# A change to a kernel

A Trainium2 kernel in raw Bass. Each change is traced through the code before it is run; then its result is given, and at the end why.

## The inputs

From the reference program:

~~~python
kernel_name = 'mk_flamingo_gated_d4_seqx_r4_9e7516'
~~~

The reference program's inputs, by name, type and shape:

~~~text
x: float32 [8, 112, 1024]
ctx_4096: float32 [8, 375, 1024]
g_xattn: float32 [4]
g_ffn: float32 [4]
L0_xattn_Wq: float32 [1536, 1024]
L0_xattn_Wk: float32 [384, 1024]
L0_xattn_Wv: float32 [384, 1024]
L0_xattn_Wo: float32 [1024, 1536]
L0_ffn_qweight: int8 [1024, 1024]
L0_ffn_wparams: float32 [1024]
L0_ffn_bias: float32 [1024]
L1_xattn_Wq: float32 [1024, 1024]
L1_xattn_bq: float32 [1024]
L1_xattn_Wk: float32 [1024, 1024]
L1_xattn_bk: float32 [1024]
L1_ffn_Wq: float32 [64, 1024]
L1_ffn_Wr: float32 [48, 64]
L1_ffn_aux_keys: float32 [256, 64]
L1_ffn_aux_values: float32 [256, 1024]
L1_ffn_Wvd: float32 [64, 1024]
L1_ffn_Wvu: float32 [1024, 64]
L1_ffn_Wu1: float32 [256, 1024]
L1_ffn_bu1: float32 [256]
L1_ffn_Wu2: float32 [1, 256]
L1_ffn_bu2: float32 [1]
L1_ffn_gate_w1: float32 []
L1_ffn_gate_bias: float32 []
L1_ffn_log_rel: float32 [256]
L2_xattn_Wq: float32 [1024, 1024]
L2_xattn_Wk: float32 [1024, 256]
L2_xattn_Wv: float32 [1024, 256]
L2_xattn_Wo: float32 [1024, 1024]
L2_ffn_w_gate_up: float32 [8192, 1024]
L2_ffn_w_down: float32 [1024, 4096]
L3_xattn_affine_w: float32 [16]
L3_xattn_affine_b: float32 [1]
L3_ffn_gate_w: float32 [8, 1024]
L3_ffn_lora_A: float32 [8, 64, 1024]
L3_ffn_lora_B: float32 [8, 1024, 64]
~~~

## The kernel

This version passes the check below. Parts that the changes do not touch are left out, as marked.

~~~python
from contextlib import ExitStack
import concourse.bass as bass
from concourse import mybir
F32 = mybir.dt.float32
BF16 = mybir.dt.bfloat16
FP8 = mybir.dt.float8e4
I8 = mybir.dt.int8
U32 = mybir.dt.uint32
ALU = mybir.AluOpType
ACT = mybir.ActivationFunctionType
AX = mybir.AxisListType.X
B, Q, D = 8, 112, 1024
CTX = 375
# ... lines 14 to 16 left out
CT = 125
CTILES = CTX // CT
# ... lines 19 to 24 left out
        self.full = [ctx.enter_context(nc.semaphore(f"bank_full{k}")) for k in range(8)]
        self.free = [ctx.enter_context(nc.semaphore(f"bank_free{k}")) for k in range(8)]
        self.used = [0] * 8
class Turns:
    def __init__(self, banks, order, rounds):
        self.banks, self.at, self.per = banks, {}, [0] * 8
        for name, k in order:
# ... lines 32 to 36 left out
    def tile(self, name):
        return self.banks.tile[self.at[name][0]]
    def full(self, name):
        return self.banks.full[self.at[name][0]]
    def free(self, name):
        return self.banks.free[self.at[name][0]]
    def count(self, name, turn):
        k, n = self.at[name]
        return turn * self.per[k] + (self.start[k] + n + 1)
# ... lines 46 to 59 left out
class Consts:
    def __init__(self, nc, ctx):
        s = Scope(nc, ctx, "const")
        self.ident = s.sb("ident", [P, P])
# ... lines 64 to 69 left out
def setup(nc, C, banks, g_xattn, g_ffn, masks):
    with ExitStack() as ctx:
# ... lines 72 to 75 left out
        def _(sp):
            sp.dma_start(C.ident[:], masks["ident"]).then_inc(loaded, 16)
# ... lines 78 to 84 left out
        def _(dve):
            dve.wait_ge(loaded, 48)
            dve.tensor_copy(C.identb[:], C.ident[:])
# ... lines 88 to 220 left out
def quantised_ffn(nc, C, banks, gate, x_in, x_out, qweightT, wparams, bias):
    QMAX = 127.0
    with ExitStack() as ctx:
# ... lines 224 to 231 left out
        qT = s_.sb("qT", [P, 2, KC, Q], BF16)
# ... lines 233 to 246 left out
        turns = Turns(banks, [(("T", s), s) for s in range(2)]
                      + [(("y", s, n), 2 + 2 * s + n) for s in range(2) for n in range(2)], PAIRS)
# ... lines 249 to 281 left out
        def _(pe):
            pe.wait_ge(w_cast, 2)
            with pe.Fori(0, PAIRS) as p:
# ... lines 285 to 292 left out
                for s in range(2):
                    pe.wait_ge(qT_ready, p * 2 + (s + 1))
                    for n in range(2):
                        t = ("y", s, n)
                        pe.wait_ge(turns.free(t), turns.count(t, p))
                        for k in range(KC):
                            mm = pe.matmul(turns.tile(t)[0:Q, :], qT[:, s, k, :], w[:, k, n * 512:(n + 1) * 512],
# ... lines 300 to 302 left out
        def _(act):
# ... lines 304 to 307 left out
            def pair(p, last):
                for s in range(2):
# ... lines 310 to 312 left out
                    act.copy(qT[:, s, :, :], o[:, 0:KC * Q].rearrange("p (k q) -> p k q", k=KC)).then_inc(turns.free(t), 1)
# ... lines 314 to 346 left out
def turn_rows(pe, C, turns, src, name, s, p, n=2):
    for h in range(n):
        t = (name, s, h)
        pe.wait_ge(turns.free(t), turns.count(t, p))
        for k in range(4):
            c = (4 * h + k) * P
            mm = pe.transpose(turns.tile(t)[:, k * Q:(k + 1) * Q], src[:, c:c + P], C.ident[0:Q, 0:Q])
        mm.then_inc(turns.full(t), 1)
def copy_turned(act, turns, dst, name, s, p, ready, n=2):
# ... lines 356 to 361 left out
def project(pe, turns, lhsT, w, name, s, p, n=2):
# ... lines 363 to 369 left out
def plain_attention(nc, C, banks, gate, x_in, x_out, A, nearest):
    SCALE = float(D) ** -0.5
    with ExitStack() as ctx:
# ... lines 373 to 376 left out
        zT, qT, tT = (s_.sb(n, [P, 2, KC, Q]) for n in ("zT", "qT", "tT"))
        q, t_ = s_.sb("q", [Q, 2, D]), z
        cT, cN = s_.sb("ctxT", [P, 2, KC, CTX]), s_.sb("ctx", [CT, 2, CTILES, D])
        pr, pT = s_.sb("probs", [Q, 2, CTX]), s_.sb("probsT", [CT, 2, CTILES, Q])
# ... lines 381 to 394 left out
        order = []
        for st, b0, n in (("zT", 0, 2), ("q", 2, 2), ("qT", 0, 2), ("t", 2, 2), ("tT", 0, 2), ("S", 2, 1), ("pT", 3, 1),
                          ("o", 0, 2)):
            order += [((st, s, h), 4 * s + b0 + h) for s in range(2) for h in range(n)]
        turns = Turns(banks, order, PAIRS)
# ... lines 400 to 409 left out
        def _(pool):
            pool.dma_start(bq[:], rows(A["L1_xattn_bq"], Q)).then_inc(b_loaded, 16)
            pool.dma_start(bk[:], A["L1_xattn_bk"]).then_inc(b_loaded, 16)
            with pool.Fori(0, PAIRS) as p:
                for s in range(2):
                    points.load(pool, p * 2 + s, s)
                for s in range(2):
                    pool.wait_ge(ctx_free[s], p + 1)
                    pool.dma_start(cT[:, s], A["ctxT"][p * 2 + s].rearrange("(k p) n -> p k n", p=P)).then_inc(ctx_loaded[s], 16)
                    pool.dma_start(cN[:, s], A["ctx_4096"][p * 2 + s].rearrange("(t p) n -> p t n", p=CT)).then_inc(ctx_loaded[s], 16)
        @block.tensor
        def _(pe):
            pe.wait_ge(wq_loaded, 16)
            with pe.Fori(0, PAIRS) as p:
# ... lines 424 to 429 left out
                for s in range(2):
                    pe.wait_ge(q_ready, p * 2 + (s + 1))
                    turn_rows(pe, C, turns, q[:, s], "qT", s, p)
                pe.wait_ge(wk_loaded, 16)
                pe.wait_ge(b_loaded, 32)
                for s in range(2):
                    pe.wait_ge(qT_ready, p * 2 + (s + 1))
                    project(pe, turns, qT[:, s], wk, "t", s, p)
# ... lines 438 to 440 left out
                for s in range(2):
                    t = ("S", s, 0)
# ... lines 443 to 445 left out
                    for k in range(KC):
                        pe.matmul(turns.tile(t)[0:Q, 0:CTX], tT[:, s, k, :], cT[:, s, k, :], start=(k == 0), stop=(k == KC - 1))
                    for k in range(KC):
                        mm = pe.matmul(turns.tile(t)[0:Q, 400:401], qT[:, s, k, :], bk[:, k:k + 1], start=(k == 0),
                                       stop=(k == KC - 1))
                    mm.then_inc(turns.full(t), 1)
                for s in range(2):
                    t = ("pT", s, 0)
                    pe.wait_ge(probs_ready, p * 2 + (s + 1))
                    pe.wait_ge(turns.free(t), turns.count(t, p))
                    for k in range(CTILES):
                        mm = pe.transpose(turns.tile(t)[0:CT, k * Q:(k + 1) * Q], pr[:, s, k * CT:(k + 1) * CT], C.ident[0:Q, 0:Q])
                    mm.then_inc(turns.full(t), 1)
                for s in range(2):
                    pe.wait_ge(pT_ready, p * 2 + (s + 1))
                    for h in range(2):
                        t = ("o", s, h)
                        pe.wait_ge(turns.free(t), turns.count(t, p))
                        for k in range(CTILES):
                            mm = pe.matmul(turns.tile(t)[0:Q, :], pT[:, s, k, :], cN[:, s, k, h * 512:(h + 1) * 512],
                                           start=(k == 0), stop=(k == CTILES - 1))
                        mm.then_inc(turns.full(t), 1)
        @block.scalar
        def _(act):
            for s in range(2):
                norm.root(act, s, s)
            def pair(p, last):
# ... lines 473 to 476 left out
                for s in range(2):
                    copy_turned(act, turns, qT[:, s], "qT", s, p, qT_ready)
# ... lines 479 to 483 left out
                for s in range(2):
                    t = ("S", s, 0)
                    act.wait_ge(max_ready, p * 2 + (s + 1))
                    act.activation(pr[:, s, :], turns.tile(t)[0:Q, 0:CTX], ACT.Exp, bias=nmax[:, s, :], scale=SCALE,
# ... lines 488 to 497 left out
        def _(dve):
# ... lines 499 to 503 left out
            def pair(p, last):
                for s in range(2):
                    points.begin(dve, p * 2 + s, s, p)
                for s in range(2):
                    for i in range(2 - s):
                        points.sort(dve, p * 2, 0, 2 * s + i)
                    for h in range(2):
                        t = ("q", s, h)
                        c = slice(h * 512, (h + 1) * 512)
# ... lines 513 to 523 left out
                for s in range(2):
                    t = ("S", s, 0)
                    dve.wait_ge(turns.full(t), turns.count(t, p))
                    dve.tensor_copy(qbk[:, s, :], turns.tile(t)[0:Q, 400:401])
                    dve.tensor_reduce(nmax[:, s, :], turns.tile(t)[0:Q, 0:CTX], AX, ALU.max, negate=True)
# ... lines 529 to 532 left out
                for s in range(2):
                    t = ("pT", s, 0)
# ... lines 535 to 537 left out
                    dve.tensor_copy(pT[:, s, :, :], turns.tile(t)[0:CT, 0:CTILES * Q].rearrange("p (k q) -> p k q", q=Q))\
# ... lines 539 to 544 left out
                for s in range(2):
                    dve.wait_ge(x_loaded[s], p * 16 + 16)
                    for h in range(2):
                        t = ("o", s, h)
                        c = slice(h * 512, (h + 1) * 512)
# ... lines 550 to 555 left out
def memory_ffn(nc, C, banks, gate, x_in, x_out, A):
    BOT, RDIM, NSLOT, HU = 64, 48, 256, 256
    TAU_LOW, TAU_HIGH, EARLY_EXIT = 0.5, 2.0, 0.05
    with ExitStack() as ctx:
# ... lines 560 to 591 left out
        turns = Turns(banks, [(("zT", s, h), 2 * s + h) for s in range(2) for h in range(2)]
                      + [("query", 4), ("hid", 5), ("rq", 6), ("learned", 7)]
                      + [(("scores", s), s) for s in range(2)] + [(("wT", s), 2 + s) for s in range(2)] + [("v", 4)]
# ... lines 595 to 618 left out
        def _(pe):
# ... lines 620 to 632 left out
            with pe.Fori(0, PAIRS) as p:
# ... lines 634 to 658 left out
                for s in range(2):
                    t = ("scores", s)
# ... lines 661 to 664 left out
                for s in range(2):
# ... lines 666 to 668 left out
                    for c in range(2):
                        mm = pe.transpose(turns.tile(t)[:, c * Q:(c + 1) * Q], w[:, s, c * P:(c + 1) * P], C.ident[0:Q, 0:Q])
# ... lines 671 to 729 left out
        def _(dve):
# ... lines 731 to 760 left out
            def pair(p, last):
# ... lines 762 to 772 left out
                for s in range(2):
                    t = ("scores", s)
# ... lines 775 to 816 left out
                for s in range(2):
                    for h in range(2):
                        t = ("o", s, h)
                        c = slice(h * 512, (h + 1) * 512)
# ... lines 821 to 825 left out
def experts_ffn(nc, C, banks, gate, x_in, x_out, A):
    NE, RANK = 8, 64
    R = NE * RANK
    with ExitStack() as ctx:
# ... lines 830 to 845 left out
        turns = Turns(banks, [(("zT", s, i), 4 * s + i) for s in range(2) for i in range(2)]
                      + [((n, s), 4 * s + i) for n, i in (("gate", 2), ("h", 3)) for s in range(2)]
                      + [(("hT", s, 0), 4 * s) for s in range(2)]
                      + [(("o", s, i), 4 * s + 1 + i) for s in range(2) for i in range(2)], PAIRS)
# ... lines 850 to 903 left out
        def _(dve):
# ... lines 905 to 907 left out
            def pair(p, last):
# ... lines 909 to 943 left out
                for s in range(2):
                    dve.wait_ge(x_loaded[s], p * 16 + 16)
                    for i in range(2):
                        t = ("o", s, i)
                        c = slice(i * 512, (i + 1) * 512)
# ... lines 949 to 952 left out
def latent_attention(nc, C, banks, gate, x_in, x_out, A, nearest):
    H, KV, HD = 16, 4, 96
    G = H // KV
    S = CTX + Q
    DK, DQ = KV * HD, H * HD
    OC = DQ // P
    SCALE = float(HD) ** -0.5
    KT = [(k * CT, CT) for k in range(CTILES)] + [(CTX, Q)]
    with ExitStack() as ctx:
# ... lines 962 to 965 left out
        hT = s_.sb("hT", [P, KC, S])
        kT, v = s_.sb("kT", [HD, KV, S]), s_.sb("v", [P, 4, DK])
        q, qT = s_.sb("q", [Q, DQ]), s_.sb("qT", [HD, H, Q])
        pr, pT = s_.sb("probs", [Q, 2, S]), s_.sb("probsT", [P, 2, 4, Q])
# ... lines 970 to 982 left out
        groups = ([("v", i) for i in range(CTILES)] + [("zT", 0, i) for i in range(2)] + [("v", 3)]
                  + [("k", i) for i in range(KV)] + [("q", i) for i in range(3)] + [("qT", i) for i in range(4)])
        order = [(g, i % 4) for i, g in enumerate(groups)]
        for h in range(H + 3):
            if h < H:
                order.append((("S", h), 4 + h % 2))
            if 2 <= h < H + 2:
                order.append((("pT", h - 2), 6 + h % 2))
            if h >= 3 and (h - 3) % G == 0:
                order.append((("o", (h - 3) // G), (h - 3) // G % 2))
        order += [(("oT", i), 2 + i % 2) for i in range(3)] + [(("y", i), i) for i in range(2)]
        turns = Turns(banks, order, B)
        block = ctx.enter_context(nc.Block())
        @block.sync
        def _(sp):
            def load_x(b, s):
                sp.dma_start(x[:, s, :], x_in[b]).then_inc(x_loaded[s], 16)
            def load_rest(b):
                sp.wait_ge(hT_free, b + 1)
                sp.dma_start(hT[:, :, 0:CTX], A["ctxT"][b].rearrange("(k p) n -> p k n", p=P)).then_inc(ctx_loaded, 16)
# ... lines 1003 to 1024 left out
        def _(pe):
# ... lines 1026 to 1031 left out
            def sequence(b):
                pe.wait_ge(ctx_loaded, b * 16 + 16)
                for i in range(CTILES):
                    fill(("v", i), b, lambda k: hT[:, k, i * CT:(i + 1) * CT], lambda k: wv[:, k, :], CT, DK, KC)
# ... lines 1036 to 1038 left out
                fill(("v", 3), b, lambda k: hT[:, k, CTX:S], lambda k: wv[:, k, :], Q, DK, KC)
                pe.wait_ge(wk_loaded, 16)
                for i in range(KV):
                    fill(("k", i), b, lambda k: wk[:, k, i * HD:(i + 1) * HD], lambda k: hT[:, k, :], HD, S, KC)
                pe.wait_ge(wq_loaded, 16)
                for i in range(3):
                    fill(("q", i), b, lambda k: hT[:, k, CTX:S], lambda k: wq[:, k, i * 512:(i + 1) * 512], Q, 512, KC)
                for i in range(4):
                    t = ("qT", i)
                    pe.wait_ge(q_ready, b * 3 + min(3, (i * 4 * HD + 4 * HD - 1) // 512 + 1))
                    pe.wait_ge(turns.free(t), turns.count(t, b))
                    for j in range(4):
                        h = 4 * i + j
                        mm = pe.transpose(turns.tile(t)[0:HD, j * Q:(j + 1) * Q], q[:, h * HD:(h + 1) * HD], C.ident[0:Q, 0:Q])
# ... lines 1053 to 1055 left out
                for step in range(H + 3):
                    h = step
                    if h < H:
                        t = ("S", h)
                        pe.wait_ge(qT_ready, b * 4 + (h // 4 + 1))
                        pe.wait_ge(turns.free(t), turns.count(t, b))
                        pe.matmul(turns.tile(t)[0:Q, 0:S], qT[:, h, :], kT[:, h // G, :], start=True, stop=True)\
                          .then_inc(turns.full(t), 1)
                    h = step - 2
                    if 0 <= h < H:
                        t = ("pT", h)
                        pe.wait_ge(probs_ready, b * H + (h + 1))
                        pe.wait_ge(turns.free(t), turns.count(t, b))
                        for k, (c, n) in enumerate(KT):
                            mm = pe.transpose(turns.tile(t)[0:n, k * Q:(k + 1) * Q], pr[:, h % 2, c:c + n], C.ident[0:Q, 0:Q])
                        mm.then_inc(turns.full(t), 1)
                    h = step - 3
                    if h >= 0:
# ... lines 1074 to 1077 left out
                        for k, (c, n) in enumerate(KT):
                            mm = pe.matmul(turns.tile(t)[0:Q, h % G * HD:(h % G + 1) * HD], pT[0:n, h % 2, k, :],
                                           v[0:n, k, h // G * HD:(h // G + 1) * HD], start=(k == 0), stop=(k == len(KT) - 1))
                        mm.then_inc(turns.full(t) if h % G == G - 1 else heads_done, 1)
                for i in range(3):
                    t = ("oT", i)
                    pe.wait_ge(o_ready, b * KV + min(KV, (i * 512 + 511) // (G * HD) + 1))
                    pe.wait_ge(turns.free(t), turns.count(t, b))
                    for j in range(4):
                        c = (4 * i + j) * P
                        mm = pe.transpose(turns.tile(t)[:, j * Q:(j + 1) * Q], o[:, c:c + P], C.ident[0:Q, 0:Q])
# ... lines 1089 to 1096 left out
        def _(act):
            with act.Fori(0, PAIRS) as p:
                for s in range(2):
# ... lines 1100 to 1104 left out
                    for i in range(CTILES):
                        empty(("v", i), v[0:CT, i, :], turns.tile(("v", i))[0:CT, 0:DK])
                        if i == 1:
                            points.squares(act, b, 0, 0)
                    copy_turned(act, turns, hT[:, :, CTX:S], "zT", 0, b, zT_ready)
                    empty(("v", 3), v[0:Q, 3, :], turns.tile(("v", 3))[0:Q, 0:DK])
                    act.drain().then_inc(v_ready, 1)
                    for i in range(KV):
                        empty(("k", i), kT[:, i, :], turns.tile(("k", i))[0:HD, 0:S])
# ... lines 1114 to 1119 left out
                    for i in range(4):
                        empty(("qT", i), qT[:, 4 * i:4 * i + 4, :],
                              turns.tile(("qT", i))[0:HD, 0:4 * Q].rearrange("p (j q) -> p j q", j=4))
                        act.drain().then_inc(qT_ready, 1)
                    for h in range(H):
                        t = ("S", h)
                        act.wait_ge(max_ready, b * H + (h + 1))
                        if h >= 2:
                            act.wait_ge(turns.full(("pT", h - 2)), turns.count(("pT", h - 2), b))
                        act.activation(pr[:, h % 2, :], turns.tile(t)[0:Q, 0:S], ACT.Exp, bias=nmax[:, h:h + 1],
# ... lines 1130 to 1141 left out
                    act.dma_start(x_out[b], x[:, s, :]).then_inc(x_stored[s], 16)
        @block.vector
        def _(dve):
            dve.sem_inc(hT_free, 1)
            points.credits(dve)
            with dve.Fori(0, PAIRS) as p:
                for s in range(2):
                    b = p * 2 + s
                    dve.wait_ge(x_loaded[s], p * 16 + 16)
                    norm.statistics(dve, x[:, s, :], 0)
                    norm.scale(dve, x[:, s, :], z[:], 0, b).then_inc(z_ready, 1)
                    points.begin(dve, b, 0, b)
                    for i in range(5):
                        points.sort(dve, b, 0, i)
                    for step in range(H + 3):
                        h = step
                        if h < H:
                            t = ("S", h)
                            dve.wait_ge(turns.full(t), turns.count(t, b))
                            dve.tensor_reduce(nmax[:, h:h + 1], turns.tile(t)[0:Q, 0:S], AX, ALU.max, negate=True)\
                               .then_inc(max_ready, 1)
                        h = step - 2
                        if 0 <= h < H:
                            t = ("pT", h)
                            dve.wait_ge(turns.full(t), turns.count(t, b))
                            if h >= 2:
                                g = h - 2
                                if g % G == G - 1:
                                    dve.wait_ge(turns.full(("o", g // G)), turns.count(("o", g // G), b))
                                else:
                                    dve.wait_ge(heads_done, b * (H - KV) + (g - g // G + 1))
                            dve.tensor_copy(pT[0:CT, h % 2, 0:3, :], turns.tile(t)[0:CT, 0:3 * Q].rearrange("p (k q) -> p k q", k=3))
                            dve.tensor_copy(pT[0:Q, h % 2, 3, :], turns.tile(t)[0:Q, 3 * Q:4 * Q]).then_inc(turns.free(t), 1)
                            dve.drain().then_inc(pT_ready, 1)
                        h = step - 3
                        if h >= 0 and h % G == G - 1:
                            g = h // G
                            t = ("o", g)
                            dve.reciprocal(rsum[:, g * G:(g + 1) * G], rsum[:, g * G:(g + 1) * G])
                            dve.drain()
                            dve.wait_ge(turns.full(t), turns.count(t, b))
                            dve.tensor_tensor(o[:, g * G * HD:(g + 1) * G * HD].rearrange("q (h d) -> q h d", h=G),
                                              turns.tile(t)[0:Q, 0:G * HD].rearrange("q (h d) -> q h d", h=G),
                                              rsum[:, g * G:(g + 1) * G].unsqueeze(2).broadcast_to([Q, G, HD]), ALU.mult)\
                               .then_inc(turns.free(t), 1)
                            dve.drain().then_inc(o_ready, 1)
def grouped_attention(nc, C, banks, gate, x_in, x_out, A, wall, scales, codes):
    HD, QUADS = 32, 8
    DKV = 256
    SCALE = float(HD) ** -0.5
    with ExitStack() as ctx:
        s_ = Scope(nc, ctx, "grouped")
        wq, wo = s_.sb("wq", [P, KC, D]), s_.sb("wo", [P, KC, D])
        wk, wv = s_.sb("wk", [P, KC, DKV]), s_.sb("wv", [P, KC, DKV])
        x, z = s_.sb("x", [Q, 2, D]), s_.sb("z", [Q, D])
        zT, qT = (s_.sb(n, [P, KC, Q]) for n in ("zT", "qT"))
        oT = zT
        cT = s_.sb("ctxT", [P, 2, KC, CTX])
        kT, v = s_.sb("kT", [P, 2, CTX]), s_.sb("v", [CT, CTILES, DKV])
        pr, pT = s_.sb("probs", [Q, 3, 4, CTX]), s_.sb("probsT", [CT, 2, CTILES, 4, Q])
        q = pr[:, 0].rearrange("q j n -> q (j n)")[:, 0:D]
        nmax, rsum = s_.sb("nmax", [Q, QUADS, 4]), s_.sb("rsum", [Q, QUADS, 4])
        raw, rounded, code = s_.sb("raw", [P, 2, 4 * D]), s_.sb("rounded", [P, 2, D], BF16), s_.sb("code", [P, 2, 4 * D], FP8)
        scale, rscale = s_.sb("scale", [P, 2, 4]), s_.sb("rscale", [P, 2, 4])
        raw_loaded = [s_.sem(f"raw_loaded{i}") for i in range(2)]
        code_stored = [s_.sem(f"code_stored{i}") for i in range(2)]
        raw_free, rounded_ready, code_ready = s_.sem("raw_free"), s_.sem("rounded_ready"), s_.sem("code_ready")
        norm = Norm(s_, 1)
        wkv_loaded, wq_loaded, wo_loaded = s_.sem("wkv_loaded"), s_.sem("wq_loaded"), s_.sem("wo_loaded")
        x_loaded = [s_.sem(f"x_loaded{i}") for i in range(2)]
        x_stored = [s_.sem(f"x_stored{i}") for i in range(2)]
        ctx_loaded = [s_.sem(f"ctx_loaded{i}") for i in range(2)]
        ctx_free = [s_.sem(f"ctx_free{i}") for i in range(2)]
        z_ready, zT_ready, v_ready, q_ready, qT_ready = (
            s_.sem(n) for n in ("z_ready", "zT_ready", "v_ready", "q_ready", "qT_ready"))
        last_ready = s_.sem("last_ready")
        passed = s_.sem("passed")
        max_ready, exp_ready, sum_ready, probs_ready, pT_ready, heads_done, oT_ready, x_done = (
            s_.sem(n) for n in ("max_ready", "exp_ready", "sum_ready", "probs_ready", "pT_ready", "heads_done", "oT_ready", "x_done"))
        order = [(("k", i), i) for i in range(2)] + [(("zT", 0, i), 5 + i) for i in range(2)] + [(("v", 0), 4)]
# ... lines 1222 to 1231 stand in the diff
                order.append((("o", (m - 3) // 4), 7))
        order += [(("y", 0, i), 6 - i) for i in range(2)]
        turns = Turns(banks, order, B)
        block = ctx.enter_context(nc.Block())
        def unit(p, s, n):
            i = 3 * s + n
            return i % 2, p * 3 + i // 2, (p * 4 + (2 * s + n) if n < 2 else p * 2 + (16 + s))
        def every(eng, sequence):
            with eng.Fori(0, PAIRS - 1) as p:
                for s in range(2):
                    sequence(p, s, False)
            for s in range(2):
                sequence(PAIRS - 1, s, s == 1)
        @block.sync
        def _(sp):
            sp.dma_start(wk[:], fold(A["L2_xattn_Wk"])).then_inc(wkv_loaded, 16)
            sp.dma_start(cT[:, 0], A["ctxT"][0].rearrange("(k p) n -> p k n", p=P)).then_inc(ctx_loaded[0], 16)
            sp.dma_start(wv[:], fold(A["L2_xattn_Wv"])).then_inc(wkv_loaded, 16)
            for s in range(2):
                sp.dma_start(x[:, s, :], x_in[s]).then_inc(x_loaded[s], 16)
            sp.dma_start(wq[:], fold(A["L2_xattn_Wq"])).then_inc(wq_loaded, 16)
            sp.dma_start(cT[:, 1], A["ctxT"][1].rearrange("(k p) n -> p k n", p=P)).then_inc(ctx_loaded[1], 16)
            sp.dma_start(wo[:], fold(A["L2_xattn_Wo"])).then_inc(wo_loaded, 16)
            def sequence(p, s, last):
                for n in range(3):
                    slot, turn, u = unit(p, s, n)
                    sp.wait_ge(code_ready, p * 6 + (3 * s + n + 1))
                    sp.dma_start(codes[u], code[:, slot, :].bitcast(U32)).then_inc(code_stored[slot], 16)
                    sp.dma_start(scales[u], scale[:, slot, :]).then_inc(code_stored[slot], 16)
                more = not isinstance(p, int)
                if more:
                    sp.wait_ge(ctx_free[s], p + 1)
                    sp.dma_start(cT[:, s], A["ctxT"][p * 2 + (s + 2)].rearrange("(k p) n -> p k n", p=P)).then_inc(ctx_loaded[s], 16)
                sp.wait_ge(x_done, p * 2 + (s + 1))
                sp.dma_start(x_out[p * 2 + s], x[:, s, :]).then_inc(x_stored[s], 16)
                sp.wait_ge(x_stored[s], p * 16 + 16)
                if more:
                    sp.dma_start(x[:, s, :], x_in[p * 2 + (s + 2)]).then_inc(x_loaded[s], 16)
            every(sp, sequence)
            for i in range(2):
                sp.wait_ge(code_stored[i], 32 * 3 * PAIRS + 32)
        @block.tensor
        def _(pe):
            pe.wait_ge(wkv_loaded, 32)
            def fill(t, b, lhsT, rhs, m, n, chunks):
                pe.wait_ge(turns.free(t), turns.count(t, b))
                for k in range(chunks):
                    mm = pe.matmul(turns.tile(t)[0:m, 0:n], lhsT(k), rhs(k), start=(k == 0), stop=(k == chunks - 1))
                mm.then_inc(turns.full(t), 1)
            def turned(p, s, n, first, last):
                for i in range(first, last):
                    t = ("w", n, i)
                    pe.wait_ge(rounded_ready, (p * 6 + (3 * s + n)) * 4 + (i + 1))
                    pe.wait_ge(turns.free(t), turns.count(t, p * 2 + s))
                    o = turns.tile(t)[:].bitcast(BF16)
                    for k in range(KC):
                        mm = pe.transpose(o[:, k * P:(k + 1) * P], rounded[:, i % 2, k * P:(k + 1) * P], C.identb[:])
                    mm.then_inc(turns.full(t), 1)
            with pe.Fori(0, PAIRS) as p:
                for s in range(2):
                    b = p * 2 + s
                    pe.wait_ge(ctx_loaded[s], p * 16 + 16)
                    for i in range(2):
                        fill(("k", i), b, lambda k: wk[:, k, i * P:(i + 1) * P], lambda k: cT[:, s, k, :], P, CTX, KC)
                    def values(i):
                        fill(("v", i), b, lambda k: cT[:, s, k, i * CT:(i + 1) * CT], lambda k: wv[:, k, :], CT, DKV, KC)
                    pe.wait_ge(z_ready, b + 1)
                    turn_rows(pe, C, turns, z, "zT", 0, b)
                    values(0)
                    turned(p, s, 0, 0, 2)
                    pe.wait_ge(zT_ready, b + 1)
                    pe.wait_ge(wq_loaded, 16)
                    for i in range(2):
                        fill(("q", 0, i), b, lambda k: zT[:, k, :], lambda k: wq[:, k, i * 512:(i + 1) * 512], Q, 512, KC)
                        turned(p, s, i, 2 * (1 - i), 2 * (1 - i) + 2)
                    values(1)
                    turned(p, s, 1, 2, 4)
# ... lines 1309 to 1351 stand in the diff
        @block.scalar
        def _(act):
            for i in range(2):
                act.sem_inc(code_stored[i], 32)
            norm.root(act, 0, 0)
            def sequence(p, s, last):
                b = p * 2 + s
                def coded(n, first, last):
                    slot, turn, _ = unit(p, s, n)
                    if first == 0:
                        act.wait_ge(code_stored[slot], turn * 32 + 32)
                    for i in range(first, last):
                        t = ("w", n, i)
                        act.wait_ge(turns.full(t), turns.count(t, b))
                        act.sem_inc(passed, 1)
                        o = code[:, slot, :].rearrange("p (k i c) -> p k i c", i=4, c=P)[:, :, i, :] if n < 2 else \
                            code[:, slot, i * D:(i + 1) * D].rearrange("p (k c) -> p k c", c=P)
                        act.copy(o, turns.tile(t)[:].bitcast(BF16).rearrange("p (k c) -> p k c", c=P), saturate=False)\
                           .then_inc(turns.free(t), 1)
                    if last == 4:
                        act.drain().then_inc(code_ready, 1)
                def empty(t, dst, src, scale=1.0):
                    act.wait_ge(turns.full(t), turns.count(t, b))
                    act.activation(dst, src, ACT.Copy, scale=scale).then_inc(turns.free(t), 1)
                for i in range(2):
                    empty(("k", i), kT[:, i, :], turns.tile(("k", i))[:, 0:CTX])
                copy_turned(act, turns, zT, "zT", 0, b, zT_ready)
                def values(i):
                    empty(("v", i), v[:, i, :], turns.tile(("v", i))[0:CT, 0:DKV])
                values(0)
                coded(0, 0, 2)
                for i in range(2):
                    empty(("q", 0, i), q[:, i * 512:(i + 1) * 512], turns.tile(("q", 0, i))[0:Q, :], scale=SCALE)
                    if i == 1:
                        act.drain().then_inc(q_ready, 1)
                    coded(i, 2 * (1 - i), 2 * (1 - i) + 2)
                values(1)
                coded(1, 2, 4)
                copy_turned(act, turns, qT, "qT", 0, b, qT_ready)
# ... lines 1391 to 1397 stand in the diff
                    if m >= 2:
                        if m == 5:
                            act.wait_ge(turns.full(("o", 0)), turns.count(("o", 0), b))
                        else:
                            act.wait_ge(heads_done, b * 6 + (m - 1 - (m > 5)))
                    act.activation(pT[:, m % 2, 2, :, :], turns.tile(t)[0:CT, 0:4 * Q].rearrange("p (j q) -> p j q", j=4),
                                   ACT.Copy).then_inc(turns.free(t), 1)
                    act.drain().then_inc(last_ready, 1)
                def outputs(g):
                    empty(("o", g), oT[:, 4 * g:4 * g + 4, :],
                          turns.tile(("o", g))[:, 0:4 * Q].rearrange("p (m q) -> p m q", m=4))
                    act.drain().then_inc(oT_ready, 1)
                for m in range(QUADS + 2):
                    if m < QUADS:
                        for j in range(4):
                            t = ("S", m, j)
                            act.wait_ge(max_ready, (b * QUADS + m) * 4 + (j + 1))
                            if m >= 3 and j == 0:
                                u = ("pT", m - 3, 2)
# ... lines 1417 to 1427 stand in the diff
            every(act, sequence)
        @block.gpsimd
        def _(pool):
            for i in range(2):
                pool.dma_start(raw[:, i], wall[i]).then_inc(raw_loaded[i], 16)
            def sequence(p, s, last):
                b = p * 2 + s
                for n in range(3):
                    after = 3 * s + n + 2
                    if isinstance(p, int) and after >= 6:
                        continue
                    slot, _, u = unit(p + after // 6, after // 3 % 2, after % 3)
                    pool.wait_ge(raw_free, p * 6 + (3 * s + n + 1))
                    pool.dma_start(raw[:, slot], wall[u]).then_inc(raw_loaded[slot], 16)
                for m in range(QUADS):
                    pool.wait_ge(sum_ready, b * QUADS + (m + 1))
                    pool.sem_inc(passed, 1)
                    for j in range(4):
                        pool.tensor_scalar(pr[:, m % 3, j, :], pr[:, m % 3, j, :], rsum[:, m, j:j + 1], 1.0, ALU.mult, ALU.mult)\
                            .then_inc(probs_ready, 1)
            every(pool, sequence)
        @block.vector
        def _(dve):
            def rounding(p, s, n):
                slot, turn, _ = unit(p, s, n)
                m = 4 if n < 2 else 1
                sc, rs = scale[:, slot, 0:m], rscale[:, slot, 0:m]
                dve.wait_ge(raw_loaded[slot], turn * 16 + 16)
                dve.wait_ge(code_stored[slot], turn * 32 + 32)
                dve.tensor_reduce(sc, raw[:, slot, :].rearrange("p (r w) -> p r w", r=m), AX, ALU.max, apply_absolute_value=True)
                dve.drain()
                divide(dve, sc, rs, 7.0)
                dve.tensor_scalar(sc, sc, 1e-8, None, ALU.max)
                dve.drain()
                dve.reciprocal(rs, sc)
                dve.drain()
                for i in range(4):
                    v = raw[:, slot, i * D:(i + 1) * D]
                    dve.tensor_scalar(v, v, rscale[:, slot, i % m:i % m + 1], MAGIC, ALU.mult, ALU.add)
                dve.drain()
                for i in range(4):
                    if i >= 2 or n >= 1:
                        t = ("w", n, i - 2) if i >= 2 else ("w", n - 1, i + 2)
                        dve.wait_ge(turns.full(t), turns.count(t, p * 2 + s))
                    op = dve.tensor_scalar(rounded[:, i % 2, :], raw[:, slot, i * D:(i + 1) * D], MAGIC, 7.0, ALU.subtract, ALU.min)
                    op.then_inc(rounded_ready, 1)
                dve.drain().then_inc(raw_free, 1)
            def normalised(p, s, b):
                dve.wait_ge(x_loaded[s], p * 16 + 16)
                norm.statistics(dve, x[:, s, :], 0)
                norm.scale(dve, x[:, s, :], z[:], 0, b).then_inc(z_ready, 1)
            dve.memset(scale[:], 1.0)
            dve.drain()
            normalised(0, 0, 0)
            def sequence(p, s, last):
                b = p * 2 + s
                for n in range(3):
                    rounding(p, s, n)
                for step in range(QUADS + 2):
                    m = step
                    if m < QUADS:
                        for j in range(4):
                            t = ("S", m, j)
                            dve.wait_ge(turns.full(t), turns.count(t, b))
                            dve.tensor_reduce(nmax[:, m, j:j + 1], turns.tile(t)[0:Q, 0:CTX], AX, ALU.max, negate=True)\
                               .then_inc(max_ready, 1)
                        dve.wait_ge(exp_ready, b * QUADS + (m + 1))
                        dve.reciprocal(rsum[:, m, :], rsum[:, m, :]).then_inc(sum_ready, 1)
                    m = step - 2
                    if m >= 0:
                        if m >= 2:
                            if m == 5:
                                dve.wait_ge(turns.full(("o", 0)), turns.count(("o", 0), b))
                            else:
                                dve.wait_ge(heads_done, b * 6 + (m - 1 - (m > 5)))
                        for k in range(2):
                            t = ("pT", m, k)
                            dve.wait_ge(turns.full(t), turns.count(t, b))
                            dve.tensor_copy(pT[:, m % 2, k, :, :], turns.tile(t)[0:CT, 0:4 * Q].rearrange("p (j q) -> p j q", j=4))\
                               .then_inc(turns.free(t), 1)
# ... lines 1508 to 1510 left out
                for i in range(2):
                    t = ("y", 0, i)
                    c = slice(i * 512, (i + 1) * 512)
# ... lines 1514 to 1518 left out
def hadamard_ffn(nc, C, banks, gate, x_in, x_out, A, scales, codes):
    F, NF, STEPS = 4096, 32, 8
    G = NF // STEPS
    SPLIT = 80
    with ExitStack() as ctx:
# ... lines 1524 to 1532 left out
        qT, hqT = s_.sb("qT", [P, KC, Q], BF16), s_.sb("hqT", [P, NF, Q], BF16)
# ... lines 1534 to 1547 left out
        order = [("xT", 0), ("sx", 1)]
        for j in range(STEPS):
            order += [(("g", j), 2 * (j % 2)), (("u", j), 2 * (j % 2) + 1)]
        ahead = Turns(banks, order, B)
        turns = Turns(banks, [(("h", i), 4 + i % 2) for i in range(8)], B)
# ... lines 1553 to 1590 left out
        def _(pe):
            def entered(b):
# ... lines 1593 to 1601 left out
                pe.matmul(ahead.tile(t)[:, 0:Q], sx[:].broadcast_to([Q, P]), C.ident[0:Q, 0:Q], start=True, stop=True)\
                  .then_inc(ahead.full(t), 1)
            def gate_and_up(b, between=lambda j: None):
                pe.wait_ge(qT_ready, b + 1)
                for j in range(STEPS):
                    between(j)
                    for name, u0 in (("g", 0), ("u", 8)):
# ... lines 1609 to 1611 left out
                        for i in range(G):
                            f = G * j + i
                            for k in range(KC):
                                c = (k * 4 + f % 4) * P
                                mm = pe.matmul(ahead.tile(t)[:, i * Q:(i + 1) * Q], wgu[:, u0 + f // 4, c:c + P], qT[:, k, :],
# ... lines 1617 to 1622 left out
            for i in range(2):
                t = ("sd", i)
                pe.wait_ge(prep.free(t), prep.count(t, 0))
                for u in range(4):
                    mm = pe.matmul(prep.tile(t)[0:Q, u * P:(u + 1) * P], sd[:, 4 * i + u, 0:1].broadcast_to([P, Q]), C.ident[:],
                                   start=True, stop=True)
                mm.then_inc(prep.full(t), 1)
            def turned(b):
                pe.wait_ge(hq_ready, b + 1)
                for i in range(4):
                    t = ("hT", i)
                    pe.wait_ge(behind.free(t), behind.count(t, b))
                    o = behind.tile(t)[:].bitcast(BF16)
                    for c in range(8):
                        mm = pe.transpose(o[:, c * Q:(c + 1) * Q], hq[:, (8 * i + c) * P:(8 * i + c + 1) * P], C.identb[0:Q, 0:Q])
                    mm.then_inc(behind.full(t), 1)
# ... lines 1639 to 1648 left out
            def sequence(b, slot, turn, first, gate_up, quantise):
# ... lines 1650 to 1658 left out
                if not first:
                    turned(b - 1)
# ... lines 1661 to 1666 left out
            turned(B - 1)
# ... lines 1668 to 1670 left out
        def _(act):
            def entered(b):
                act.wait_ge(ahead.full("xT"), ahead.count("xT", b))
                act.copy(qT[:], ahead.tile("xT")[:].bitcast(BF16)[:, 0:KC * Q].rearrange("p (k q) -> p k q", k=KC))\
# ... lines 1675 to 1700 left out
            def turned(b):
                for i in range(4):
                    t = ("hT", i)
                    act.wait_ge(behind.full(t), behind.count(t, b))
                    act.copy(hqT[:, 8 * i:8 * i + 8, :], behind.tile(t)[:].bitcast(BF16)[:, 0:8 * Q].rearrange("p (c q) -> p c q", c=8))\
                       .then_inc(behind.free(t), 1)
                act.drain().then_inc(hqT_ready, 1)
            def sequence(b, slot, turn, first, gate_up, quantise):
# ... lines 1709 to 1716 left out
                if not first:
                    turned(b - 1)
# ... lines 1719 to 1721 left out
            turned(B - 1)
# ... lines 1723 to 1750 left out
        def _(dve):
# ... lines 1752 to 1776 left out
            def step(b, j):
# ... lines 1778 to 1805 left out
            for j in range(STEPS):
                if j == STEPS - 1:
                    statistics(1)
                step(0, j)
            quantised(1)
            dve.wait_ge(sdb_ready, 1)
            def finished(b, slot, turn, i):
# ... lines 1813 to 1815 left out
                c = slice(i * 512, (i + 1) * 512)
# ... lines 1817 to 1824 left out
            def sequence(b, slot, turn, first, gate_up, quantise):
                dve.wait_ge(ha_ready, b + 1)
                dve.sem_inc(sum_ready, 1)
                for k in range(5):
# ... lines 1829 to 1831 left out
                    if gate_up:
                        step(b + 1, k)
# ... lines 1834 to 1839 left out
                if gate_up:
                    step(b + 1, 5)
# ... lines 1842 to 1845 left out
                if gate_up:
                    step(b + 1, 6)
                if quantise:
                    statistics(b + 2)
                if gate_up:
                    step(b + 1, 7)
# ... lines 1852 to 1858 left out
def gather_points(nc, C, banks, gate, x_in, x_out, A, nearest):
    K, R, AR = 16, Q // 16, KC * Q // 16
    U = 2 * K
    with ExitStack() as ctx:
# ... lines 1863 to 1866 left out
        bias, count, eights = s_.sb("bias", [P, 1]), s_.sb("count", [P, 1]), s_.sb("eights", [P, KC])
# ... lines 1868 to 1901 left out
        order = []
        for name, i in steps:
            if name == "spread":
                order += [((name, i, h), 2 * (i % 2) + h) for h in range(2)]
            elif name == "look":
                order.append(((name, i), 4 + i % 2))
            elif name == "back":
                order += [((name, i, h), 6 + h) for h in range(2)]
            else:
                order.append(((name, i), 6 + i % 2))
        turns = Turns(banks, order, PAIRS)
# ... lines 1913 to 1945 left out
        def _(pe):
            pe.wait_ge(wsel_ready, 1)
            with pe.Fori(0, PAIRS) as p:
                for name, i in steps:
# ... lines 1950 to 1978 left out
                    elif name == "turn":
# ... lines 1980 to 1983 left out
                        for j in range(4):
                            mm = pe.transpose(turns.tile(t)[0:AR, j * P:(j + 1) * P], val[:, (4 * i + j) % K].rearrange("p r t -> p (r t)"),
                                              C.ident[:])
                        mm.then_inc(turns.full(t), 1)
                    else:
                        pe.wait_ge(back_loaded, p * 32 + (16 * i + 16))
                        for h in range(2):
                            t = (name, i, h)
                            pe.wait_ge(turns.free(t), turns.count(t, p))
                            for j in range(4):
                                mm = pe.transpose(turns.tile(t)[0:Q, j * P:(j + 1) * P], back[:, i, 4 * h + j, :], C.ident[:])
# ... lines 1995 to 2097 left out
def layout(a):
# ... lines 2099 to 2111 left out
    order = [16 * (m // 4) + 4 * j + m % 4 for m in range(8) for j in range(4)]
    out["L2_xattn_Wq"] = a["L2_xattn_Wq"].reshape(D, 32, 32)[:, order].reshape(D, D)
    out["L2_xattn_Wo"] = a["L2_xattn_Wo"].reshape(32, 32, D)[order].reshape(D, D)
# ... lines 2115 to 2124 left out
    out["ident"] = np.eye(P, dtype=np.float32)
# ... lines 2126 to 2133 left out
        C = Consts(nc, ctx)
# ... lines 2135 to 2171 left out
~~~

## The check

Each version is built for the chip and then run in the instruction-level simulator with its race detector on. The run must end, and the outputs must be finite and agree with the reference within bounds. A version can fail by a data race, a semaphore race, a deadlock, NaN or inf, wrong values, a read of memory that it has not written, or a refusal by the build. The simulator fills memory that was never written with NaN and refuses most reads of bytes that still belong to an earlier tile.

## Change 1, to the kernel above

~~~diff
--- before.py
+++ after.py
@@ -1222,10 +1222,12 @@
         order += [(("w", 0, 0), 3), (("w", 0, 1), 7), (("q", 0, 0), 0), (("w", 0, 2), 3), (("w", 0, 3), 7), (("q", 0, 1), 1)]
         order += [(("w", 1, 0), 3), (("w", 1, 1), 7), (("v", 1), 5), (("w", 1, 2), 6), (("w", 1, 3), 7)]
         order += [(("qT", 0, i), 2 + i) for i in range(2)] + [(("v", 2), 6)]
-        order += [(("w", 2, i), (4, 7, 5, 7)[i]) for i in range(4)]
+        order += [(("w", 2, i), (4, 7)[i]) for i in range(2)]
         for m in range(QUADS + 3):
             if m < QUADS:
                 order += [(("S", m, j), j) for j in range(4)]
+            if m == 0:
+                order += [(("w", 2, i), (0, 0, 5, 7)[i]) for i in range(2, 4)]
             if 2 <= m < QUADS + 2:
                 order += [(("pT", m - 2, k), 4 + k) for k in range(CTILES)]
             if m >= 3 and (m - 3) % 4 == 0:
@@ -1309,43 +1311,49 @@
                     pe.wait_ge(q_ready, b + 1)
                     turn_rows(pe, C, turns, q, "qT", 0, b)
                     values(2)
-                    turned(p, s, 2, 0, 4)
+                    turned(p, s, 2, 0, 2)
                     pe.wait_ge(qT_ready, b + 1)
-                    for step in range(QUADS + 3):
-                        m = step
-                        if m < QUADS:
-                            for j in range(4):
-                                t = ("S", m, j)
-                                r = slice(j * HD, (j + 1) * HD)
-                                pe.wait_ge(turns.free(t), turns.count(t, b))
-                                pe.matmul(turns.tile(t)[0:Q, 0:CTX], qT[r, m, :], kT[r, m // 4, :], start=True, stop=True)\
-                                  .then_inc(turns.full(t), 1)
-                        m = step - 2
-                        if 0 <= m < QUADS:
+                    def scores(m, j):
+                        t = ("S", m, j)
+                        r = slice(j * HD, (j + 1) * HD)
+                        pe.wait_ge(turns.free(t), turns.count(t, b))
+                        pe.matmul(turns.tile(t)[0:Q, 0:CTX], qT[r, m, :], kT[r, m // 4, :], start=True, stop=True)\
+                          .then_inc(turns.full(t), 1)
+                    def transposed(m, k):
+                        if k == 0:
                             pe.wait_ge(probs_ready, (b * QUADS + (m + 1)) * 4)
-                            for k in range(CTILES):
-                                t = ("pT", m, k)
-                                pe.wait_ge(turns.free(t), turns.count(t, b))
-                                for j in range(4):
-                                    mm = pe.transpose(turns.tile(t)[0:CT, j * Q:(j + 1) * Q], pr[:, m % 3, j, k * CT:(k + 1) * CT],
-                                                      C.ident[0:Q, 0:Q])
-                                mm.then_inc(turns.full(t), 1)
-                        m = step - 3
-                        if m >= 0:
-                            t = ("o", m // 4)
+                        t = ("pT", m, k)
+                        pe.wait_ge(turns.free(t), turns.count(t, b))
+                        for j in range(4):
+                            mm = pe.transpose(turns.tile(t)[0:CT, j * Q:(j + 1) * Q], pr[:, m % 3, j, k * CT:(k + 1) * CT],
+                                              C.ident[0:Q, 0:Q])
+                        mm.then_inc(turns.full(t), 1)
+                    def mixed(m, k):
+                        t = ("o", m // 4)
+                        if k == 0:
                             pe.wait_ge(pT_ready, b * QUADS + (m + 1))
                             pe.wait_ge(last_ready, b * QUADS + (m + 1))
                             if m == 0:
                                 pe.wait_ge(v_ready, b + 1)
                             if m % 4 == 0:
                                 pe.wait_ge(turns.free(t), turns.count(t, b))
-                            for k in range(CTILES):
-                                for j in range(4):
-                                    g = 4 * (m // 4) + j
-                                    mm = pe.matmul(turns.tile(t)[j * HD:(j + 1) * HD, (m % 4) * Q:(m % 4 + 1) * Q],
-                                                   v[:, k, g * HD:(g + 1) * HD], pT[:, m % 2, k, j, :],
-                                                   start=(k == 0), stop=(k == CTILES - 1))
+                        for j in range(4):
+                            g = 4 * (m // 4) + j
+                            mm = pe.matmul(turns.tile(t)[j * HD:(j + 1) * HD, (m % 4) * Q:(m % 4 + 1) * Q],
+                                           v[:, k, g * HD:(g + 1) * HD], pT[:, m % 2, k, j, :],
+                                           start=(k == 0), stop=(k == CTILES - 1))
+                        if k == CTILES - 1:
                             mm.then_inc(turns.full(t) if m % 4 == 3 else heads_done, 1)
+                    for m in range(QUADS + 3):
+                        for j in range(4):
+                            if m < QUADS:
+                                scores(m, j)
+                            if m == 0 and j >= 2:
+                                turned(p, s, 2, j, j + 1)
+                            if j < CTILES and 2 <= m < QUADS + 2:
+                                transposed(m - 2, j)
+                            if j < CTILES and m >= 3:
+                                mixed(m - 3, j)
                     pe.wait_ge(oT_ready, b * 2 + 2)
                     pe.wait_ge(wo_loaded, 16)
                     project(pe, turns, oT, wo, "y", 0, b)
@@ -1391,7 +1399,7 @@
                 values(2)
                 act.drain().then_inc(v_ready, 1)
                 act.sem_inc(ctx_free[s], 1)
-                coded(2, 0, 4)
+                coded(2, 0, 2)
                 def last_tile(m):
                     t = ("pT", m, 2)
                     act.wait_ge(turns.full(t), turns.count(t, b))
@@ -1417,11 +1425,13 @@
                                 act.wait_ge(turns.full(u), turns.count(u, b))
                             act.activation(pr[:, m % 3, j, :], turns.tile(t)[0:Q, 0:CTX], ACT.Exp, bias=nmax[:, m, j:j + 1],
                                            accum_out=rsum[:, m, j:j + 1]).then_inc(turns.free(t), 1)
+                            if m == 7 and j == 0:
+                                outputs(0)
                         act.drain().then_inc(exp_ready, 1)
+                    if m == 0:
+                        coded(2, 2, 4)
                     if m >= 2:
                         last_tile(m - 2)
-                    if m == 7:
-                        outputs(0)
                 if not last:
                     norm.root(act, 0, b + 1)
                 outputs(1)
~~~

### Trace

1. Hunks in order.
 - Bank order: `("w", 2, 0)` and `("w", 2, 1)` stay before the scores on banks 4 and 7. `("w", 2, 2)` and `("w", 2, 3)` move after `("S", 0, j)`, on `(0, 0, 5, 7)[i]`, which is banks 5 and 7.
 - PE: `turned(p, s, 2, 0, 4)` becomes `turned(p, s, 2, 0, 2)`. The step loop becomes `scores`, `transposed` and `mixed`, interleaved by `j`, with turned tiles 2 and 3 placed after `scores(0, 2)` and `scores(0, 3)`.
 - ACT: `coded(2, 0, 4)` becomes `coded(2, 0, 2)`, and `coded(2, 2, 4)` runs after the four exps of m = 0. `outputs(0)` moves from after `last_tile(5)` to after the exp of m = 7, j = 0.
 - No new buffer or semaphore.

2. Does the new order change any bank's turn number? Bank 4: `w(2,0)`, then `pT(0,0)`. Bank 5: `v(1)`, `w(2,2)`, `pT(0,1)`. Bank 7: `w(1,3)`, `w(2,1)`, `w(2,3)`, `o(0)`, `o(1)`. Banks 0 to 3 hold only S tiles in that stretch. The order within each bank is the old one, so `per` and the position `n` do not move. The lines that fill `start` are left out, but their input per bank is unchanged. PE issue order agrees: `mixed(0, 0)` on bank 7 comes at m = 3, after `turned` tile 3 at m = 0.

3. Rounded tiles 2 and 3. DVE writes `rounded[:, 0]` for i = 2 after `full(("w", 2, 0))`, and `rounded[:, 1]` for i = 3 after `full(("w", 2, 1))`. PE issues both of those tiles before `qT_ready`, so DVE finishes `rounding(p, s, 2)` without needing a score. PE `turned(.., 2, 3)` then waits `rounded_ready` at (6p+3s+2)*4+3, which DVE reaches before its first S reduce. Tile 3 needs bank 7 free after `w(2,1)`, and ACT gives that in `coded(2, 0, 2)` before any exp. No cycle here.

4. Can the next sequence's `rounding(.., 0)` overwrite `rounded` while PE still reads it? For n = 0, i = 0 and 1 have no full wait. The old code was covered because tiles 2 and 3 preceded every S. Now `w(2,3)` follows `scores(0, 3)`, but it precedes `scores(1, 0)`, and DVE waits `full(("S", 1, 0))` and later tiles before the next rounding. The Trainium skill states that matmuls complete in program order on TensorE, so the read is over.

5. ACT at m = 0: exps for j = 0..3, `exp_ready`, then `coded(2, 2, 4)`. `scores(0, 3)` sits behind `turned` tile 2, which depends only on DVE's rounding and bank 5 free from `values(1)`. PE's next need of ACT, `scores(1, j)`, is the free from exp (0, j), already given. `transposed(0, 1)` at m = 2 needs bank 5 freed by `coded(2, 2, 4)`, which has no later dependency. `code_ready` still rises once per n, after `last == 4` and a drain. The `code_stored` wait remains in the `first == 0` call, before either half writes. SP needs only that count and holds nothing ACT wants in between.

6. Does the interleaving close a cycle in a middle step, m = 4? PE order: `scores(4,0)`, `transposed(2,0)`, `mixed(1,0)`, `scores(4,1)`, and so on to `scores(4,3)`.
 - `scores(4,0)` needs exp (3,0): ACT loop 3.
 - `transposed(2,0)` needs `probs_ready` (8b+3)*4: the pool after `sum_ready` of m = 2, from DVE step 2. It also needs bank 4 freed by DVE's copy of `pT(1,0)` in DVE step 3.
 - DVE step 3 needs `exp_ready` of m = 3, whose scores all ended in PE step 3.
 - `transposed(2,2)` needs bank 6 freed by `last_tile(1)`, ACT loop 3.
 - `mixed(1,0)` needs `pT_ready` 8b+2 (DVE step 3) and `last_ready` 8b+2 (ACT loop 3).
 Every dependency lies in the previous step; nothing needs `scores(4,1)` or later.

7. The exception is m = 7, where `mixed(4, 0)` has `m % 4 == 0` and waits for bank 7 free from `o(0)`. `scores(7, 1)` stands behind it. If `outputs(0)` had stayed after all four exps, ACT would wait for S(7,1) while PE waited for ACT. The new place is after exp (7, 0): that needs `scores(7, 0)`, the first PE item of step 7, and `full` of `pT(4,2)`, from step 6. `outputs(0)` waits `full(("o", 0))`, which `mixed(3, 2)` raised in PE step 6. So it frees bank 7, PE passes `mixed(4,0)` and issues `scores(7,1)`. That suspicion ends at `if m == 7 and j == 0: outputs(0)`.

8. Before that point, ACT loop 6 runs `last_tile(4)`, waiting `heads_done` 6b+3, met by `mixed(2, 2)` in PE step 5. DVE step 6 waits the same value. `last_tile(5)` in loop 7 waits `full(("o", 0))`, already met. DVE `pT(6)` waits 6b+4: mixed 0, 1, 2 and 4, where `mixed(4,2)` is PE step 7. DVE `pT(7)` waits 6b+5, from `mixed(5,2)` in step 8. Step 9 has `transposed(7, k)` with `mixed(6, k)`, step 10 only `mixed(7, k)`. Bank 4 for `transposed(7,0)` is freed by DVE step 8 and bank 6 by ACT loop 8, and both finish without PE step 9.

9. Accumulation in bank 7. `mixed` opens with `start` at k = 0 in quadrants j = 0..3, and other instructions now stand between k = 0 and k = 2. Those write banks 1 and 2 (scores) and 5 and 6 (transposes). The skill's PSUM page confines a `first_mm` clear to its own 2 KiB bank and the quadrants written, so the open sums in bank 7 keep their bits. Each quadrant has one group open, since `mixed(m+1, 0)` follows `mixed(m, 2)`. The k-outer, j-inner order is the old one.

10. Bank collisions: ACT reads bank 7 in `outputs(0)` while PE is held at `mixed(4,0)` by `turns.free(t)`, and `transposed(5,0)` ahead of it uses bank 4. ACT's read of `w(2,3)` is followed by `mixed(0,0)`, which waits bank 7 free. S banks are freed only by ACT after `max_ready`, so the DVE reduce is done too. Row-tiled scores use bank j for row group j alone within their run; full-array writes there come before it, with frees between.

11. SBUF reuse. `pr[:, m % 3]` is rewritten by the exp of m after `full` of `pT(m-3, 2)`, still the last reader of that probability tile. `pT[:, m % 2]` is rewritten after `heads_done` or `full(o,0)`, raised at k = `CTILES - 1`, after all its reads. `outputs(0)` writes `oT[:, 0:4]`, which is `zT`; the q matmuls that read it ended before `q_ready`. `v_ready` remains at `mixed(0, 0)`. The moved waits `probs_ready`, `pT_ready` and `last_ready` are kept under `k == 0`, ahead of the first use.

12. Operands keep their old shapes, and `mm` is assigned in each helper before use. `free` increments on bank 5 come from ACT, then DVE, each ordered through PE. The riskiest access is `mixed(4, 0)` into bank 7 ahead of `scores(7, 1)`, closed by the early `outputs(0)`. No fault was found, so the forecast is that the version should pass.

Verdict before the run: it passes the check (chance of passing: 91 in 100).

### Result

The version passed the check.

## Why change 1 passed

A near version deadlocked:

~~~text
DeadlockException: Deadlock detected!
simulate(): machine quiescent with 28 timeline(s) still parked — deadlock:
  Core 0: DVE waits for PE, PE waits for ACT, ACT waits for DVE.
  The program has branches, so an instruction said to be still to come may never run.
  Core 0: DVE is stuck at I-7493 (TensorReduce, kernel.py:1502): bank_full1 (Sem101) is 94 and must be >= 95. PE I-4200 (Matmult, kernel.py:1281) adds 1 on each pass of its loop, and PE is stuck in that loop at I-4
~~~

From that version to this one:

~~~diff
--- before.py
+++ after.py
@@ -1426,4 +1426,6 @@
                             act.activation(pr[:, m % 3, j, :], turns.tile(t)[0:Q, 0:CTX], ACT.Exp, bias=nmax[:, m, j:j + 1],
                                            accum_out=rsum[:, m, j:j + 1]).then_inc(turns.free(t), 1)
+                            if m == 7 and j == 0:
+                                outputs(0)
                         act.drain().then_inc(exp_ready, 1)
                     if m == 0:
@@ -1431,6 +1433,4 @@
                     if m >= 2:
                         last_tile(m - 2)
-                    if m == 7:
-                        outputs(0)
                 if not last:
                     norm.root(act, 0, b + 1)
~~~

In step 7 the PE now runs `scores(7, 0)`, `transposed(5, 0)`, `mixed(4, 0)`, then `scores(7, 1)`. `mixed(4, 0)` opens `("o", 1)` on bank 7 and waits for `turns.free(t)`, which ACT gives only in `outputs(0)`. Before the change all four scores preceded that wait, so `outputs(0)` could follow all four exps of m = 7. Now it must run before the exp of j = 1, and `if m == 7 and j == 0:` puts it there. What it needs is already issued: `full(("o", 0))` comes from `mixed(3, 2)` in step 6.

The near version kept `if m == 7:` after `last_tile(m - 2)`. Its message gives the cycle: DVE, at a TensorReduce, waits for `bank_full1` to reach 95 (94 present), and bank 1 holds `("S", m, 1)`, so likely S(7, 1). PE waits for ACT, likely at `mixed(4, 0)`. ACT waits for DVE, likely on `max_ready` for exp (7, 1). The message is cut before PE's stop and does not print ACT's. The deciding rule is the Trainium skill's, on its PSUM page: matmuls start in program order, so a blocked wait holds back every later score.

The trace in hindsight. The forecast was right. Step 7 decided it: it described the cycle that the near version then showed and closed it with the line that differs. No step's conclusion is false, but the closing line of step 6, "Every dependency lies in the previous step", is inexact: by its own second item `probs_ready` goes back to DVE step 2, two steps earlier. Recounted: `heads_done` 6b+3, 6b+4 and 6b+5 in step 8, the step numbers of the `mixed` calls, and the bank 4, 5 and 7 orders of step 2 all agree with the code. Step 2 rests partly on the left-out lines that fill `start`. Step 6 takes `pT_ready` increments that lie in left-out lines. The pass settles these for the simulator; on a chip the version is not run.

To carry over. When two instruction streams on one engine are interleaved, take each wait that now stands before later work of the other stream, and check that the engine that meets it does so before it needs any of that later work.
